# A change to a kernel

A Trainium2 kernel in Tile for eight cores. Each change is traced through the code before it is run; then its result is given, and at the end why.

## The inputs

From the reference program:

~~~python
kernel_name = 'mk_flamingo_gated_d1_seqx_r8_667950'
~~~

The reference program's inputs, by name, type and shape, before any split over the cores:

~~~text
x: bfloat16 [4, 256, 256]
ctx_512: bfloat16 [4, 256, 64]
g_xattn: bfloat16 [1]
g_ffn: bfloat16 [1]
L0_xattn_W_k: bfloat16 [64, 64]
L0_xattn_b_k: bfloat16 [64]
L0_xattn_ln_gamma: bfloat16 [256]
L0_xattn_ln_beta: bfloat16 [256]
L0_ffn_gate_w: bfloat16 [256, 8]
L0_ffn_gate_b: bfloat16 [8]
L0_ffn_w1: bfloat16 [8, 256, 1024]
L0_ffn_b1: bfloat16 [8, 1024]
L0_ffn_w2: bfloat16 [8, 1024, 256]
L0_ffn_b2: bfloat16 [8, 256]
~~~

## The kernel

This version passes the check below.

~~~python
import ml_dtypes
import numpy as np
from concourse import bass, mybir
F32 = mybir.dt.float32
BF16 = mybir.dt.bfloat16
ACT = mybir.ActivationFunctionType
ALU = mybir.AluOpType
AX = mybir.AxisListType
ENG = mybir.EngineType
NB, S, D, F, E = 4, 256, 256, 1024, 8
LE = 4
P = 128
def input_shard_spec():
    return {
        "x": (("core_a", "core_b"), None, None),
        "ctx_512": (("core_a", "core_b"), None, None),
        "L0_ffn_w1": ("hbm", None, None),
        "L0_ffn_b1": ("hbm", None),
        "L0_ffn_w2": ("hbm", None, None),
        "L0_ffn_b2": ("hbm", None),
    }
def kernel(tc, ins, outs):
    nc = tc.nc
    ins = {k: h[tuple(slice(None) for _ in h.shape)] for k, h in ins.items()}
    x_d, ctx_d = ins["x"], ins["ctx_512"]
    out = outs[0][:, :, :]
    v, a, g, pe, sp = nc.vector, nc.scalar, nc.gpsimd, nc.tensor, nc.sync
    ident_d = nc.inline_tensor(np.eye(P, dtype=ml_dtypes.bfloat16), name="ident_const")
    with (
        tc.sbuf_pool(name="const", bufs=1) as cp,
        tc.sbuf_pool(name="work", bufs=2) as wp,
        tc.psum_pool(name="ps", bufs=4) as psa,
        tc.psum_pool(name="po", bufs=3) as pso,
        tc.psum_pool(name="pw", bufs=1) as psw,
        tc.manual_schedule(engines={ENG.PE, ENG.Activation, ENG.DVE, ENG.SP, ENG.Pool}),
    ):
        x_sb = cp.tile([P, 2, D], BF16, name="x_sb")
        ctx_sb = cp.tile([P, 2, 64], BF16, name="ctx_sb")
        wk_sb = cp.tile([64, 64], BF16, name="wk_sb")
        ident = cp.tile([P, P], BF16, name="ident")
        gam = cp.tile([P, 256], BF16, name="gam")
        bet = cp.tile([P, 256], BF16, name="bet")
        gg = cp.tile([P, 2], BF16, name="gg")
        b1r = cp.tile([32, P], BF16, name="b1r")
        b2r = cp.tile([LE, D], BF16, name="b2r")
        gw = cp.tile([P, 2, E], BF16, name="gw")
        gb = cp.tile([1, E], BF16, name="gb")
        w1 = [cp.tile([P, 2, F], BF16, name=f"w1_{e}") for e in range(LE)]
        w2 = [cp.tile([P, 8, D], BF16, name=f"w2_{e}") for e in range(LE)]
        sp.dma_start(out=ctx_sb[:], in_=ctx_d[0].rearrange("(t p) d -> p t d", p=P))
        sp.dma_start(out=wk_sb[:], in_=ins["L0_xattn_W_k"])
        sp.dma_start(out=ident[:], in_=ident_d[:, :])
        sp.dma_start(out=x_sb[:, 0, :], in_=x_d[0, 0:P, :])
        sp.dma_start(out=x_sb[:, 1, :], in_=x_d[0, P:S, :])
        sp.dma_start(out=gam[:], in_=ins["L0_xattn_ln_gamma"].unsqueeze(0).broadcast_to([P, 256]))
        sp.dma_start(out=bet[:], in_=ins["L0_xattn_ln_beta"].unsqueeze(0).broadcast_to([P, 256]))
        g.dma_start(out=gg[:, 0:1], in_=ins["g_xattn"].unsqueeze(0).broadcast_to([P, 1]))
        g.dma_start(out=gg[:, 1:2], in_=ins["g_ffn"].unsqueeze(0).broadcast_to([P, 1]))
        g.dma_start(out=b1r[:], in_=ins["L0_ffn_b1"].rearrange("e (c p) -> (e c) p", p=P))
        pid = g.partition_id()
        hb = pid % 2
        gwd = ins["L0_ffn_gate_w"].rearrange("(k p) e -> p k e", p=P)
        gbd = ins["L0_ffn_gate_b"].unsqueeze(0)
        g.dma_start(out=gw[:, :, 0:LE], in_=gwd[:, :, bass.ds(hb * LE, LE)])
        g.dma_start(out=gw[:, :, LE:E], in_=gwd[:, :, bass.ds(LE - hb * LE, LE)])
        g.dma_start(out=gb[:, 0:LE], in_=gbd[:, bass.ds(hb * LE, LE)])
        g.dma_start(out=gb[:, LE:E], in_=gbd[:, bass.ds(LE - hb * LE, LE)])
        g.dma_start(out=b2r[:], in_=ins["L0_ffn_b2"])
        for e in range(LE):
            sp.dma_start(out=w1[e][:], in_=ins["L0_ffn_w1"][e].rearrange("(k p) f -> p k f", p=P))
            sp.dma_start(out=w2[e][:], in_=ins["L0_ffn_w2"][e].rearrange("(c p) d -> p c d", p=P))
        a.preload_act_table_set("natural_log_exp_and_others")
        negj = cp.tile([P, 256], BF16, name="negj")
        v.memset(negj[:], -1.0 / 256)
        ones = cp.tile([1, P], BF16, name="ones")
        v.memset(ones[:], 1.0)
        eps = cp.tile([P, 1], F32, name="eps")
        v.memset(eps[:], 1e-5)
        warm_ps = psw.tile([P, 256], F32, name="warm_ps")
        def warm(n):
            for _ in range(n):
                pe.matmul(warm_ps[:], negj[:, 0:P], negj[:], start=True, stop=True)
        warm(8)
        ctxm_ps = psa.tile([P, 64], F32, name="ctxm_ps", tag="a")
        for k in range(2):
            pe.matmul(ctxm_ps[:], negj[:, 0:P], ctx_sb[:, k, :], start=k == 0, stop=k == 1)
        cT_ps = psa.tile([64, 256], F32, name="cT_ps", tag="a")
        for k in range(2):
            pe.matmul(cT_ps[:], ctx_sb[:, k, :], negj[:], start=k == 0, stop=False)
        g_ps = pso.tile([64, 64], F32, name="g_ps", tag="o")
        pe.matmul(g_ps[:], wk_sb[:], wk_sb[:], start=True, stop=True)
        for k in range(2):
            pe.matmul(cT_ps[:, k * P:(k + 1) * P], ctx_sb[:, k, :], ident[:], start=False, stop=k == 1)
        ctxc = cp.tile([P, 2, 64], BF16, name="ctxc")
        v.tensor_tensor(ctxc[:], ctx_sb[:], ctxm_ps[:].unsqueeze(1).broadcast_to([P, 2, 64]), ALU.add)
        gram = cp.tile([64, 64], BF16, name="gram")
        a.copy(gram[:], g_ps[:])
        cT = cp.tile([64, 256], BF16, name="cT")
        v.tensor_copy(cT[:], cT_ps[:])
        xT_ps, xT, o_ps, oT, z_ps = [], [], [], [], []
        for t in range(2):
            xT_ps.append(psa.tile([P, 2, P], BF16, name=f"xT_ps{t}", tag="a"))
            xT.append(cp.tile([P, 2, P], BF16, name=f"xT{t}"))
            oT.append(cp.tile([64, P], BF16, name=f"oT{t}"))
        mv = cp.tile([P, 2, 2], F32, name="mv")
        st = cp.tile([P, 2, 6], F32, name="st")
        epx = cp.tile([P, 2], F32, name="epx")
        def x_transposes(t):
            for jt in range(2):
                pe.transpose(xT_ps[t][:, jt, :], x_sb[:, t, jt * P:(jt + 1) * P], ident[:])
        def x_stats(t):
            v.bn_stats(st[:, t, :], x_sb[:, t, :])
            v.bn_aggr(mv[:, t, :], st[:, t, :])
            v.tensor_scalar(epx[:, t:t + 1], mv[:, t, 1:2], 1e-5, 256e-6, ALU.add, ALU.mult)
        def o_mm(t):
            o_ps.append(psa.tile([64, P], F32, name=f"o_ps{t}", tag="a"))
            for jt in range(2):
                pe.matmul(o_ps[t][:], ctxc[:, jt, :], xT[t][:, jt, :], start=jt == 0, stop=jt == 1)
        t_ps = pso.tile([64, 256], F32, name="t_ps", tag="o")
        t2 = cp.tile([64, 2, 256], BF16, name="t2")
        x_transposes(0)
        pe.matmul(t_ps[:], gram[:], cT[:], start=True, stop=True)
        a.copy(xT[0][:], xT_ps[0][:])
        x_transposes(1)
        v.bn_stats(st[:, 0, :], x_sb[:, 0, :])
        v.tensor_tensor(t2[:, 1, :], t_ps[:], gam[0:64, :], ALU.mult)
        a.copy(t2[:, 0, :], t_ps[:])
        o_mm(0)
        v.tensor_copy(oT[0][:], o_ps[0][:])
        a.copy(xT[1][:], xT_ps[1][:])
        o_mm(1)
        for t in range(2):
            z_ps.append(pso.tile([P, 2, 256], F32, name=f"z_ps{t}", tag="o"))
        pe.matmul(z_ps[0][:], oT[0][:], t2[:], start=True, stop=True)
        v.bn_aggr(mv[:, 0, :], st[:, 0, :])
        v.tensor_copy(oT[1][:], o_ps[1][:])
        v.tensor_scalar(epx[:, 0:1], mv[:, 0, 1:2], 1e-5, 256e-6, ALU.add, ALU.mult)
        pe.matmul(z_ps[1][:], oT[1][:], t2[:], start=True, stop=True)
        x_stats(1)
        b1_ps = psa.tile([P, 32], BF16, name="b1_ps", tag="a")
        pe.transpose(b1_ps[:], b1r[:], ident[:32, :32])
        b1 = cp.tile([P, 32], F32, name="b1")
        warm(30)
        def col(name):
            return [cp.tile([P, 1], F32, name=f"{name}{t}") for t in range(2)]
        def wide(name, dt=F32):
            return [cp.tile([P, 256], dt, name=f"{name}{t}") for t in range(2)]
        sz, rs, nmx, sm, s1, r1 = (col(n) for n in ("sz", "rs", "nmx", "sm", "s1", "r1"))
        u, ex, x1, h = wide("u"), wide("ex"), wide("x1"), wide("h", BF16)
        junk = cp.tile([P, 256], F32, name="junk")
        tg = cp.tile([P, 2], F32, name="tg")
        tg0 = cp.tile([P, 2], F32, name="tg0")
        tgn = cp.tile([P, 1], F32, name="tgn")
        nm1 = cp.tile([P, 2], F32, name="nm1")
        for t in range(2):
            a.activation(junk[:], z_ps[t][:, 0, :], ACT.Square, accum_out=sz[t][:])
            a.activation(rs[t][:], sz[t][:], ACT.Ln, scale=1.0 / 256, bias=epx[:, t:t + 1])
            a.activation(rs[t][:], rs[t][:], ACT.Exp, scale=-0.5)
        a.activation(tg0[:], gg[:], ACT.Exp, scale=2.0)
        a.copy(b1[:], b1_ps[:])
        for t in range(2):
            v.scalar_tensor_tensor(u[t][:], z_ps[t][:, 1, :], rs[t][:], bet[:], ALU.mult, ALU.add)
            v.tensor_reduce(nmx[t][:], u[t][:], AX.X, ALU.max, negate=True)
            a.activation(ex[t][:], u[t][:], ACT.Exp, bias=nmx[t][:], accum_out=sm[t][:])
        v.tensor_scalar(tg0[:], tg0[:], 1.0, None, ALU.add)
        v.reciprocal(tg0[:], tg0[:])
        v.tensor_scalar(tg[:], tg0[:], -2.0, 1.0, ALU.mult, ALU.add)
        v.tensor_scalar(tgn[:], tg[:, 0:1], 1.0 / 256, None, ALU.mult)
        v.tensor_scalar(nm1[:], mv[:, :, 0], tgn[:], -1.0, ALU.add, ALU.mult)
        for t in range(2):
            v.reciprocal(sm[t][:], sm[t][:])
            v.tensor_scalar(sm[t][:], sm[t][:], tg[:, 0:1], None, ALU.mult)
            v.scalar_tensor_tensor(x1[t][:], ex[t][:], sm[t][:], x_sb[:, t, :], ALU.mult, ALU.add)
            a.activation(junk[:], x1[t][:], ACT.Square, bias=nm1[:, t:t + 1], accum_out=s1[t][:])
            a.activation(r1[t][:], s1[t][:], ACT.Ln, scale=1.0 / 256, bias=eps[:])
            a.activation(r1[t][:], r1[t][:], ACT.Exp, scale=-0.5)
        a.preload_act_table_set("gelu_apprx_tanh_and_others")
        hT = cp.tile([P, 2, S], BF16, name="hT")
        def h_tile(t):
            v.tensor_scalar(h[t][:], x1[t][:], nm1[:, t:t + 1], r1[t][:], ALU.add, ALU.mult)
            hT_ps = pso.tile([P, 2, P], BF16, name=f"hT_ps{t}", tag="o")
            for k in range(2):
                pe.transpose(hT_ps[:, k, :], h[t][:, k * P:(k + 1) * P], ident[:])
            v.tensor_copy(hT[:, :, t * P:(t + 1) * P], hT_ps[:])
        acc = wide("acc")
        y = wide("y", BF16)
        hid = [cp.tile([P, 8, S], BF16, name=f"hid{e}") for e in range(LE)]
        def up_mm(ph, e, ft, t0, n):
            for k in range(2):
                pe.matmul(ph, w1[e][:, k, ft * P:(ft + 1) * P], hT[:, k, t0:t0 + n], start=k == 0, stop=k == 1)
        def gelu(e, ft, ph):
            a.activation(hid[e][:, ft, :], ph, ACT.Gelu_apprx_tanh, bias=b1[:, e * 8 + ft:e * 8 + ft + 1])
        def up(e, between=None):
            for c2 in range(4):
                ph = psa.tile([P, 2, S], F32, name="ph", tag="a")
                for c in range(2):
                    ft = c2 * 2 + c
                    up_mm(ph[:, c, :], e, ft, 0, S)
                    gelu(e, ft, ph[:, c, :])
                if between is not None and c2 == 1:
                    between()
        def down(e, t):
            po = pso.tile([P, D], F32, name="po", tag="o")
            for ft in range(8):
                pe.matmul(po[:], hid[e][:, ft, t * P:(t + 1) * P], w2[e][:, ft, :], start=ft == 0, stop=ft == 7)
            dst = acc[t] if e < LE - 1 else y[t]
            v.scalar_tensor_tensor(dst[:], po[:], comb[:, t, e:e + 1], acc[t][:], ALU.mult, ALU.add)
        h_tile(0)
        ph0 = [psa.tile([P, 2, S], F32, name="ph", tag="a") for _ in range(4)]
        for ft in range(8):
            up_mm(ph0[ft // 2][:, ft % 2, 0:P], 0, ft, 0, P)
        h_tile(1)
        l_ps = pso.tile([P, 2, E], F32, name="l_ps", tag="o")
        for ft in range(8):
            up_mm(ph0[ft // 2][:, ft % 2, P:S], 0, ft, P, P)
            if ft == 1:
                for t in range(2):
                    for k in range(2):
                        pe.matmul(l_ps[:, t, :], hT[:, k, t * P:(t + 1) * P], gw[:, k, :], start=k == 0, stop=False)
                    pe.matmul(l_ps[:, t, :], ones[:], gb[:], start=False, stop=True)
        mx = cp.tile([P, 2, 8], F32, name="mx")
        hs = cp.tile([P, 2], F32, name="hs")
        th = cp.tile([P, 2, E], F32, name="th")
        ge = cp.tile([P, 2, E], F32, name="ge")
        comb = cp.tile([P, 2, E], F32, name="comb")
        hf = cp.tile([P, 1], F32, name="hf")
        cb = cp.tile([P, 2, LE], BF16, name="cb")
        cbT = cp.tile([LE, 2, P], BF16, name="cbT")
        v.tensor_scalar(hf[:], tg[:, 1:2], 0.5, None, ALU.mult)
        for t in range(2):
            v.max(mx[:, t, :], l_ps[:, t, :])
        v.tensor_tensor(hs[:], mx[:, :, 0], mx[:, :, 1], ALU.add)
        v.scalar_tensor_tensor(th[:], hs[:].unsqueeze(2).broadcast_to([P, 2, E]), -0.5, l_ps[:], ALU.mult, ALU.add)
        v.tensor_tensor(ge[:], l_ps[:], mx[:, :, 1:2].broadcast_to([P, 2, E]), ALU.is_ge)
        for ft in range(4):
            gelu(0, ft, ph0[ft // 2][:, ft % 2, :])
        a.activation(th[:], th[:], ACT.Tanh)
        for ft in range(4, 8):
            gelu(0, ft, ph0[ft // 2][:, ft % 2, :])
        v.tensor_scalar(th[:], th[:], 1.0, hf[:], ALU.add, ALU.mult)
        v.tensor_tensor(comb[:], th[:], ge[:], ALU.mult)
        v.tensor_copy(cb[:], comb[:, :, 0:LE])
        def gate_t():
            cb_ps = pso.tile([LE, 2, P], BF16, name="cb_ps", tag="o")
            for t in range(2):
                pe.transpose(cb_ps[:, t, :], cb[:, t, :], ident[:])
            v.tensor_copy(cbT[:], cb_ps[:])
        up(1, gate_t)
        for t in range(2):
            bb_ps = pso.tile([P, D], F32, name="bb_ps", tag="o")
            pe.matmul(bb_ps[:], cbT[:, t, :], b2r[:], start=True, stop=True)
            v.scalar_tensor_tensor(acc[t][:], x1[t][:], 0.5, bb_ps[:], ALU.mult, ALU.add)
        down(0, 0)
        down(0, 1)
        up(2)
        down(1, 0)
        up(3)
        down(1, 1)
        for t in range(2):
            down(2, t)
            down(3, t)
        every = [cp.tile([P, 8, D], BF16, name=f"every{t}") for t in range(2)]
        fin = [cp.tile([P, 4, D], BF16, name=f"fin{t}") for t in range(2)]
        with tc.collective(replica_groups=[list(range(8))], shared_outs=[every[0][:], every[1][:]], sems=2) as cc:
            for t in range(2):
                cc.remote_dma_broadcast_einops(every[t][:], y[t][:], remote_sem=cc.sems[t], repeat="R p f -> S p R f")
            for t in range(2):
                cc.wait_inc(cc.sems[t], 16, acquire=[every[t][:]])
        for t in range(2):
            ev = every[t][:].rearrange("p (b h) d -> p b h d", h=2)
            v.tensor_tensor(fin[t][:], ev[:, :, 0, :], ev[:, :, 1, :], ALU.add)
            sp.dma_start(out=out[:, t * P:(t + 1) * P, :].rearrange("b p d -> p b d"), in_=fin[t][:])
~~~

## The check

Each version is built for the chip and then run in the instruction-level simulator with its race detector on. The run must end, and the outputs must be finite and agree with the reference within bounds. A version can fail by a data race, a semaphore race, a deadlock, NaN or inf, wrong values, a read of memory that it has not written, or a refusal by the build. The simulator fills memory that was never written with NaN and refuses most reads of bytes that still belong to an earlier tile. Tile gives a tile its slot at its first write; tiles of one tag take their slots in the order in which the code first writes them, while other ready work may be reordered; a deadlock over slots is found when the kernel is built.

## Change 1, to the kernel above

~~~diff
--- before.py
+++ after.py
@@ -1,6 +1,10 @@
+from contextlib import ExitStack
 import ml_dtypes
 import numpy as np
 from concourse import bass, mybir
+from concourse.kernels.custom_comms.operand import get_peer_info
+from concourse.libnrt import PhysicalAddress
+from concourse.libnrt_rust import logical_to_physical_core_id
 F32 = mybir.dt.float32
 BF16 = mybir.dt.bfloat16
 ACT = mybir.ActivationFunctionType
@@ -19,6 +23,9 @@
         "L0_ffn_w2": ("hbm", None, None),
         "L0_ffn_b2": ("hbm", None),
     }
+def to_rank0(arm):
+    rank0 = logical_to_physical_core_id(arm.logical - arm.logical % 8, arm.node_id_4)
+    return get_peer_info(arm.pa, PhysicalAddress.from_phys(rank0, node_id=arm.node_id_4))
 def kernel(tc, ins, outs):
     nc = tc.nc
     ins = {k: h[tuple(slice(None) for _ in h.shape)] for k, h in ins.items()}
@@ -33,10 +40,11 @@
         tc.psum_pool(name="po", bufs=3) as pso,
         tc.psum_pool(name="pw", bufs=1) as psw,
         tc.manual_schedule(engines={ENG.PE, ENG.Activation, ENG.DVE, ENG.SP, ENG.Pool}),
+        ExitStack() as stack,
     ):
         x_sb = cp.tile([P, 2, D], BF16, name="x_sb")
         ctx_sb = cp.tile([P, 2, 64], BF16, name="ctx_sb")
-        wk_sb = cp.tile([64, 64], BF16, name="wk_sb")
+        wk_sb = cp.tile([P, 64], BF16, name="wk_sb")
         ident = cp.tile([P, P], BF16, name="ident")
         gam = cp.tile([P, 256], BF16, name="gam")
         bet = cp.tile([P, 256], BF16, name="bet")
@@ -48,7 +56,7 @@
         w1 = [cp.tile([P, 2, F], BF16, name=f"w1_{e}") for e in range(LE)]
         w2 = [cp.tile([P, 8, D], BF16, name=f"w2_{e}") for e in range(LE)]
         sp.dma_start(out=ctx_sb[:], in_=ctx_d[0].rearrange("(t p) d -> p t d", p=P))
-        sp.dma_start(out=wk_sb[:], in_=ins["L0_xattn_W_k"])
+        sp.dma_start(out=wk_sb[:].rearrange("(c p) d -> c p d", c=2), in_=ins["L0_xattn_W_k"].unsqueeze(0).broadcast_to([2, 64, 64]))
         sp.dma_start(out=ident[:], in_=ident_d[:, :])
         sp.dma_start(out=x_sb[:, 0, :], in_=x_d[0, 0:P, :])
         sp.dma_start(out=x_sb[:, 1, :], in_=x_d[0, P:S, :])
@@ -69,6 +77,12 @@
         for e in range(LE):
             sp.dma_start(out=w1[e][:], in_=ins["L0_ffn_w1"][e].rearrange("(k p) f -> p k f", p=P))
             sp.dma_start(out=w2[e][:], in_=ins["L0_ffn_w2"][e].rearrange("(c p) d -> p c d", p=P))
+        every = [cp.tile([P, 7, D], BF16, name=f"every{t}") for t in range(2)]
+        fin = [cp.tile([P, 4, D], BF16, name=f"fin{t}") for t in range(2)]
+        for t in range(2):
+            g.memset(every[t][:], 0.0)
+        cc = stack.enter_context(tc.collective(
+            replica_groups=[list(range(8))], shared_outs=[e[:] for e in every], sems=2))
         a.preload_act_table_set("natural_log_exp_and_others")
         negj = cp.tile([P, 256], BF16, name="negj")
         v.memset(negj[:], -1.0 / 256)
@@ -88,7 +102,7 @@
         for k in range(2):
             pe.matmul(cT_ps[:], ctx_sb[:, k, :], negj[:], start=k == 0, stop=False)
         g_ps = pso.tile([64, 64], F32, name="g_ps", tag="o")
-        pe.matmul(g_ps[:], wk_sb[:], wk_sb[:], start=True, stop=True)
+        pe.matmul(g_ps[:], wk_sb[0:64, :], wk_sb[0:64, :], start=True, stop=True)
         for k in range(2):
             pe.matmul(cT_ps[:, k * P:(k + 1) * P], ctx_sb[:, k, :], ident[:], start=False, stop=k == 1)
         ctxc = cp.tile([P, 2, 64], BF16, name="ctxc")
@@ -116,31 +130,32 @@
             o_ps.append(psa.tile([64, P], F32, name=f"o_ps{t}", tag="a"))
             for jt in range(2):
                 pe.matmul(o_ps[t][:], ctxc[:, jt, :], xT[t][:, jt, :], start=jt == 0, stop=jt == 1)
-        t_ps = pso.tile([64, 256], F32, name="t_ps", tag="o")
+        t_ps = [pso.tile([64, 256], F32, name=f"t_ps{i}", tag="o") for i in range(2)]
         t2 = cp.tile([64, 2, 256], BF16, name="t2")
+        warm(2)
         x_transposes(0)
-        pe.matmul(t_ps[:], gram[:], cT[:], start=True, stop=True)
         a.copy(xT[0][:], xT_ps[0][:])
+        for i in range(2):
+            pe.matmul(t_ps[i][:], gram[:], cT[:], start=True, stop=True)
+        v.tensor_tensor(t2[:, 1, :], t_ps[1][:], gam[0:64, :], ALU.mult)
+        a.copy(t2[:, 0, :], t_ps[0][:])
+        o_mm(0)
         x_transposes(1)
-        v.bn_stats(st[:, 0, :], x_sb[:, 0, :])
-        v.tensor_tensor(t2[:, 1, :], t_ps[:], gam[0:64, :], ALU.mult)
-        a.copy(t2[:, 0, :], t_ps[:])
-        o_mm(0)
         v.tensor_copy(oT[0][:], o_ps[0][:])
         a.copy(xT[1][:], xT_ps[1][:])
+        for t in range(2):
+            z_ps.append(pso.tile([P, 2, 256], F32, name=f"z_ps{t}", tag="o"))
+        warm(1)
+        pe.matmul(z_ps[0][:], oT[0][:], t2[:], start=True, stop=True)
+        x_stats(0)
         o_mm(1)
-        for t in range(2):
-            z_ps.append(pso.tile([P, 2, 256], F32, name=f"z_ps{t}", tag="o"))
-        pe.matmul(z_ps[0][:], oT[0][:], t2[:], start=True, stop=True)
-        v.bn_aggr(mv[:, 0, :], st[:, 0, :])
         v.tensor_copy(oT[1][:], o_ps[1][:])
-        v.tensor_scalar(epx[:, 0:1], mv[:, 0, 1:2], 1e-5, 256e-6, ALU.add, ALU.mult)
         pe.matmul(z_ps[1][:], oT[1][:], t2[:], start=True, stop=True)
         x_stats(1)
         b1_ps = psa.tile([P, 32], BF16, name="b1_ps", tag="a")
         pe.transpose(b1_ps[:], b1r[:], ident[:32, :32])
         b1 = cp.tile([P, 32], F32, name="b1")
-        warm(30)
+        warm(16)
         def col(name):
             return [cp.tile([P, 1], F32, name=f"{name}{t}") for t in range(2)]
         def wide(name, dt=F32):
@@ -150,6 +165,7 @@
         junk = cp.tile([P, 256], F32, name="junk")
         tg = cp.tile([P, 2], F32, name="tg")
         tg0 = cp.tile([P, 2], F32, name="tg0")
+        hf = cp.tile([P, 1], F32, name="hf")
         tgn = cp.tile([P, 1], F32, name="tgn")
         nm1 = cp.tile([P, 2], F32, name="nm1")
         for t in range(2):
@@ -162,11 +178,12 @@
             v.scalar_tensor_tensor(u[t][:], z_ps[t][:, 1, :], rs[t][:], bet[:], ALU.mult, ALU.add)
             v.tensor_reduce(nmx[t][:], u[t][:], AX.X, ALU.max, negate=True)
             a.activation(ex[t][:], u[t][:], ACT.Exp, bias=nmx[t][:], accum_out=sm[t][:])
-        v.tensor_scalar(tg0[:], tg0[:], 1.0, None, ALU.add)
+        g.tensor_scalar(tg0[:], tg0[:], 1.0, None, ALU.add)
         v.reciprocal(tg0[:], tg0[:])
-        v.tensor_scalar(tg[:], tg0[:], -2.0, 1.0, ALU.mult, ALU.add)
-        v.tensor_scalar(tgn[:], tg[:, 0:1], 1.0 / 256, None, ALU.mult)
-        v.tensor_scalar(nm1[:], mv[:, :, 0], tgn[:], -1.0, ALU.add, ALU.mult)
+        g.tensor_scalar(tg[:], tg0[:], -2.0, 1.0, ALU.mult, ALU.add)
+        g.tensor_scalar(tgn[:], tg[:, 0:1], 1.0 / 256, None, ALU.mult)
+        g.tensor_scalar(nm1[:], mv[:, :, 0], tgn[:], -1.0, ALU.add, ALU.mult)
+        g.tensor_scalar(hf[:], tg[:, 1:2], 0.5, None, ALU.mult)
         for t in range(2):
             v.reciprocal(sm[t][:], sm[t][:])
             v.tensor_scalar(sm[t][:], sm[t][:], tg[:, 0:1], None, ALU.mult)
@@ -194,9 +211,9 @@
             for c2 in range(4):
                 ph = psa.tile([P, 2, S], F32, name="ph", tag="a")
                 for c in range(2):
-                    ft = c2 * 2 + c
-                    up_mm(ph[:, c, :], e, ft, 0, S)
-                    gelu(e, ft, ph[:, c, :])
+                    up_mm(ph[:, c, :], e, c2 * 2 + c, 0, S)
+                for c in range(2):
+                    gelu(e, c2 * 2 + c, ph[:, c, :])
                 if between is not None and c2 == 1:
                     between()
         def down(e, t):
@@ -223,10 +240,8 @@
         th = cp.tile([P, 2, E], F32, name="th")
         ge = cp.tile([P, 2, E], F32, name="ge")
         comb = cp.tile([P, 2, E], F32, name="comb")
-        hf = cp.tile([P, 1], F32, name="hf")
         cb = cp.tile([P, 2, LE], BF16, name="cb")
         cbT = cp.tile([LE, 2, P], BF16, name="cbT")
-        v.tensor_scalar(hf[:], tg[:, 1:2], 0.5, None, ALU.mult)
         for t in range(2):
             v.max(mx[:, t, :], l_ps[:, t, :])
         v.tensor_tensor(hs[:], mx[:, :, 0], mx[:, :, 1], ALU.add)
@@ -259,14 +274,22 @@
         for t in range(2):
             down(2, t)
             down(3, t)
-        every = [cp.tile([P, 8, D], BF16, name=f"every{t}") for t in range(2)]
-        fin = [cp.tile([P, 4, D], BF16, name=f"fin{t}") for t in range(2)]
-        with tc.collective(replica_groups=[list(range(8))], shared_outs=[every[0][:], every[1][:]], sems=2) as cc:
-            for t in range(2):
-                cc.remote_dma_broadcast_einops(every[t][:], y[t][:], remote_sem=cc.sems[t], repeat="R p f -> S p R f")
-            for t in range(2):
-                cc.wait_inc(cc.sems[t], 16, acquire=[every[t][:]])
-        for t in range(2):
-            ev = every[t][:].rearrange("p (b h) d -> p b h d", h=2)
-            v.tensor_tensor(fin[t][:], ev[:, :, 0, :], ev[:, :, 1, :], ALU.add)
-            sp.dma_start(out=out[:, t * P:(t + 1) * P, :].rearrange("b p d -> p b d"), in_=fin[t][:])
+        for arm in tc.SwitchCoreId([ENG.Pool], n=256):
+            rank = arm.logical % 8
+            if rank == 0:
+                cc.wait_entry_barrier(synchronizes=[e[:] for e in every])
+                peers = [type(arm)(k, n=256) for k in range(256)]
+                peers = [p for p in peers if p.node_id_4 == arm.node_id_4 and 0 < p.logical - arm.logical < 8]
+                for t in range(2):
+                    cc.wait_inc(cc.sems[t], sum(to_rank0(p).peer_dma_mask.bit_count() for p in peers), acquire=[every[t][:]])
+            else:
+                to = to_rank0(arm)
+                for t in range(2):
+                    cc.remote_dma(every[t][:, rank - 1, :], y[t][:], remote_sem=cc.sems[t], pid=to.peer_pid,
+                                  routing_id=to.peer_routing_id, dma_engine_mask=to.peer_dma_mask)
+        for t in range(2):
+            ot = out[:, t * P:(t + 1) * P, :].rearrange("b p d -> p b d")
+            ev = every[t][:, 1:7, :].rearrange("p (b h) d -> p b h d", h=2)
+            v.tensor_tensor(fin[t][:, 0, :], y[t][:], every[t][:, 0, :], ALU.add)
+            v.tensor_tensor(fin[t][:, 1:4, :], ev[:, :, 0, :], ev[:, :, 1, :], ALU.add)
+            sp.dma_start(out=ot, in_=fin[t][:])
~~~

### Trace

1. Hunks in order.
- Imports, and `to_rank0`, which maps a core to peer information for rank 0.
- `ExitStack` entered last in the `with`.
- `wk_sb` grows to [128, 64], filled by one DMA through a `c p d` view.
- `every` ([P,7,D]) and `fin` move up. `every` is zeroed on Pool, and the collective opens early.
- The Gram matmul reads `wk_sb[0:64, :]`.
- `t_ps` becomes two tiles of tag "o". The x transposes, `o_mm`, z matmuls and statistics are reordered, and warm counts change.
- `hf` moves up, and five small `tensor_scalar` steps move to or sit on Pool.
- `up` issues both matmul groups before both gelus.
- The broadcast becomes sends to rank 0 inside `SwitchCoreId`. The final sum uses `y` plus seven slots.

2. `wk_sb[:].rearrange("(c p) d -> c p d", c=2)` is an SBUF destination with counts 2, 64, 64. Dim 0 steps 64 partitions, dim 1 steps one partition, dim 2 steps one element. Does this place row p on partitions p and 64+p?
In the flat reading, trip c=0,p=0 writes partition 0; c=0,p=63 partition 63; c=1,p=0 partition 64; c=1,p=63 partition 127. All 128 rows are then written once, and the source is a legal broadcast.
The Trainium skill (DMA: Bandwidth & Descriptors) warns that an SBUF-side pattern whose non-leading dim steps whole partitions builds and runs, but on the chip takes its partition from dim 0 only. By that rule partitions 1 to 63 of `wk_sb` stay unwritten, and `pe.matmul(g_ps[:], wk_sb[0:64, :], wk_sb[0:64, :], ...)` would read them. Whether the simulator follows the flat reading or the chip is not shown by a printed line. This stays open as the main risk.

3. Are the extra `t_ps` tiles able to block tag "o", which has three slots? First writes run `g_ps` (slot 0), `t_ps[0]` (1), `t_ps[1]` (2), `z_ps[0]`, `z_ps[1]`, then `hT_ps0`.
`z_ps[0]` needs the release of `g_ps`, read by `a.copy(gram[:], g_ps[:])`, which precedes both t matmuls. `z_ps[1]` needs a t slot, read by the t2 writers, and `z_ps[0]`'s matmul already needs both halves of t2. `hT_ps0` takes the other t slot. No wait points forward.

4. Tag "a" has four slots. First writes: `ctxm_ps`, `cT_ps`, `xT_ps0`, `o_ps0`, then `xT_ps1` reusing `ctxm_ps` (read by `ctxc`), `o_ps1` reusing `cT_ps` (read by the `cT` copy), and `b1_ps` reusing `xT_ps0`. `xT_ps1`'s `tile()` call is earlier than `o_ps0`'s, but the slot goes by first write.
Each releasing read is earlier on its queue than anything that needs the new tile. PSUM totals 4+3+1 = 8 banks, as many as exist.

5. Could the new engine order form a cycle?
PE: `x_transposes(0)`, t0, t1, `o_mm(0)`, `x_transposes(1)`, `warm(1)`, z0, `o_mm(1)`, z1.
ACT: gram, xT0, t2 first half, xT1.
DVE: ctxc, cT, t2 second half, oT0, statistics 0, oT1, statistics 1.
z0 waits on oT0 and t2, both ahead of anything dependent on z0. `o_mm(1)` waits on xT1, which waits on the second transposes, issued earlier. The graph is acyclic.

6. `t_ps[0]` is read by ACT and `t_ps[1]` by DVE. They are separate tiles, and each pads to a bank, so the two readers use different banks. The warm matmuls write only `warm_ps`, which nothing reads.

7. Pool arithmetic: `tg0`, `tg`, `tgn`, `nm1`, `hf` and `mv` are all SBUF tiles, so the ban on Pool touching PSUM is respected. `tg0` comes from the ACT Exp; the +1 is on Pool, the reciprocal on DVE, the next op on Pool; Tile supplies those semaphores.
`tgn` is a [P,1] scalar read in place by the same partitions, hence the same Q7 core. `hf` equals `0.5*tg[:,1]` and is written before its use in `th`. `mv` has both halves from `x_stats(0)` and `x_stats(1)` before `nm1`.

8. `up`: `ph` is [P,2,256] F32, 2048 bytes, one bank. For c=0, k=0 starts and k=1 stops; then c=1's start clears the bits of the whole bank. Does this lose c=0? Its accumulation is already finished, and clearing removes bits, not data. Both gelus follow. At c2=3 the indices are 6 and 7, so `hid` receives all eight.

9. `every` indices: rank 1 writes slot 0, rank 4 slot 3, rank 7 slot 6. On rank 0, `fin[:,0]` is y0 plus slot 0. `every[t][:, 1:7, :]` with h=2 pairs slots (1,2), (3,4), (5,6), which are ranks (2,3), (4,5), (6,7). That matches the old pairs with b = 0..3.

10. Who orders the zero fill and the incoming data? `g.memset(every[t][:], 0.0)` precedes the collective that names `every` as `shared_outs`, and rank 0 executes `cc.wait_entry_barrier(synchronizes=[e[:] for e in every])`. The senders name no barrier explicitly; how `remote_dma` waits for the receiver is not printed, and the Trainium skill does not say.

11. Semaphore sum: rank 0 collects seven peers, since `0 < p.logical - arm.logical < 8`, and sums each mask's bit count. Each sender passes that same `peer_dma_mask` as its `dma_engine_mask`. With one increment per engine, the sum is exactly the increments for that t. `cc.sems[0]` and `cc.sems[1]` are distinct, so neither wait can be met by the other's DMAs. The old constant 16 agrees with two engines from each of eight senders.

12. On ranks 1 to 7 no data arrive. `every` holds zeros there, so `fin` is finite but partial. Whether their outputs are compared is not printed. The deliberate zero fill fits a result taken from rank 0; had all ranks been compared, this would be wrong values.

13. Lifetime and space: `every` shrinks from 8 to 7 rows per tile, and `wk_sb` stays 128 bytes per partition. The old pool also held `every` and `fin` permanently, so no overflow arises. `y` is written by `down(3, t)` before the switch and never overwritten.

14. Weighing: slots, banks, engine order, indices and counts close. The riskiest access is the `wk_sb` view of step 2. The flat reading covers all partitions before the Gram matmul, while the chip rule would give unwritten rows. Next come the rank-0-only result and the unseen barrier behaviour. The forecast is a pass, with step 2 as the likeliest failure, a read of unwritten memory.

Verdict before the run: it passes the check (chance of passing: 60 in 100).

### Result

The version read memory that it had not written, or went out of bounds.

~~~text
concourse.bass_interp.WorkerFailure: Worker process crashed during simulation: 1 (exit code 1), 2 (exit code 1), 3 (exit code 1), 4 (exit code 1), 5 (exit code 1), 6 (exit code 1), 7 (exit code 1), 8 (exit code 1)
Worker 1 raised ValueError: wk_sb_113: access pattern [[4096, 2], [1, 4096]] at element offset 0, with 2-byte elements, spans bytes [0, 8192) of each partition, counted from the tensor's first byte there, but the tensor's bytes there are [0, 128). On trn2 a run past the end does not wrap into the next partition: it lands on whatever is allocated after the tensor in the same one. Keep the access inside the tensor, or allocate one tensor that covers the whole range
(The other workers' errors are in this exception's `raised`, and on stderr.)
~~~

## Trying a fix

Step 2 found this fault: the destination `c p d` view of `wk_sb` steps partitions in a later dimension. The message's [[4096, 2], [1, 4096]] is two rows of 64*64 elements, 8192 bytes, against 128 bytes per partition. Two DMAs over partition slices repair it.

~~~diff
--- before.py
+++ after.py
@@ -57,5 +57,6 @@
         w2 = [cp.tile([P, 8, D], BF16, name=f"w2_{e}") for e in range(LE)]
         sp.dma_start(out=ctx_sb[:], in_=ctx_d[0].rearrange("(t p) d -> p t d", p=P))
-        sp.dma_start(out=wk_sb[:].rearrange("(c p) d -> c p d", c=2), in_=ins["L0_xattn_W_k"].unsqueeze(0).broadcast_to([2, 64, 64]))
+        for c in range(2):
+            sp.dma_start(out=wk_sb[c * 64:(c + 1) * 64, :], in_=ins["L0_xattn_W_k"])
         sp.dma_start(out=ident[:], in_=ident_d[:, :])
         sp.dma_start(out=x_sb[:, 0, :], in_=x_d[0, 0:P, :])
~~~

Each DMA now has a [64, 64] destination whose partitions come from dimension 0, and the two fill all 128 rows within 128 bytes per partition. The Gram matmul reads rows 0 to 63, which the first DMA writes. One more DMA on SP adds no space. The other SBUF views keep `p` first. The remaining risk is a hidden fault in the collective: the senders' barrier, the semaphore totals, or outputs of ranks 1 to 7. Chance of passing: 77 in 100.

The patched version passed the check.

The pass confirms that addressing rows through partition slices cures the fault; the patched version was not run on a chip. It gives up only the single broadcast DMA. `wk_sb[64:128, :]` is filled but read by no printed line, so the earlier `cp.tile([64, 64], ...)` with its plain load would also do. "two rows of 64*64 elements" means two partitions, each with a run of that length; a tile row holds 64.

## Why change 1 failed

The partition comes from dim 0 alone, a rule in the Trainium skill (DMA: Bandwidth & Descriptors). Before the change, the [64, 64] tile was loaded through `out=wk_sb[:]`, whose dim 0 is the partition. The kernel would be wrong on the chip too, by the same page: such a DMA builds and runs, lands in unrelated SBUF bytes, and leaves rows 1 to 63 unfilled for the matmul.

The trace in hindsight. Step 2 reached the place and cited the right rule, then left it open: "Whether the simulator follows the flat reading or the chip is not shown by a printed line." The flat reading was given equal standing without support. The stated check lists no tolerance for a mis-addressed access, and the page gives only one outcome for a `(k p) f -> p k f` kind of SBUF view: wrong bytes.

Step 2 also stopped halfway in the arithmetic. It saw that partitions 1 to 63 stay unwritten, but not that 64 rows × 128 bytes then run along each of partitions 0 and 64, far past a 128-byte row. The printed shapes give this.

Step 14 carried the error on: it forecast a pass, and named a read of unwritten memory as the likeliest failure, where the out-of-bounds write comes earlier.

Step 11 calls `cc.wait_inc` a wait. Its count is not at fault, but the call itself only declares that count, and this core's later accesses of `every[t][:]` wait for it. The doubts of steps 10 and 12 concern lines that also stand in the patched version, which passed.

To carry over. When a later dim of a DMA's SBUF side steps whole partitions, as in `(c p) d -> c p d`, take the partition from dim 0 alone and compare the bytes that the remaining dims span with the tile's bytes per partition. A destination walked through a DGE shape register is exempt. Here 8192 against 128 decides the case.
